# A change to a kernel

A Trainium2 kernel in raw Bass. Each change is traced through the code before it is run; then its result is given, and at the end why.

## The reference

~~~python
import numpy as np
import jax
import jax.numpy as jnp
def _softmax(x, axis=-1):
    return jax.nn.softmax(x, axis=axis)
def _gelu(x):
    return jax.nn.gelu(x, approximate=True)
def _silu(x):
    return jax.nn.silu(x)
def _sigmoid(x):
    return jax.nn.sigmoid(x)
def _layernorm(x, axis=-1, eps=1e-05):
    m = jnp.mean(x, axis=axis, keepdims=True)
    v = jnp.var(x, axis=axis, keepdims=True)
    return (x - m) / jnp.sqrt(v + eps)
def _scatter_add(tgt, idx, src, axis=0):
    return tgt.at[idx].add(src)
def _segment_sum(src, seg, n):
    return jax.ops.segment_sum(src, seg, n)
kernel_name = 'mk_adj_preln_d1_adj_r2_539ac5'
def setup_inputs(seed: int=0):
    np.random.seed(seed)
    _w = jnp.asarray
    def _rec_inputs():
        import jax
        import jax.numpy as jnp
        _gk = jax.random.key(seed)
        x = -0.0002928 + 1 * jax.random.normal(jax.random.fold_in(_gk, 1), (4096, 256), jnp.float32)
        _a = jax.random.bernoulli(jax.random.fold_in(_gk, 2), 0.00390625, (4096, 4096))
        adj = _a.astype(jnp.int32)
        return (x, adj)
    x, adj = _rec_inputs()
    def _L0_gnn_setup():
        import jax, jax.numpy as jnp
        import numpy as np
        N = 4096
        IN_F = 256
        OUT_F = 256
        ALPHA = 0.2
        NEG_INF = -9000000000000000.0
        key = jax.random.key(seed)
        k1, k2, k3, k4, k5 = jax.random.split(key, 5)
        x = jax.random.normal(k1, (N, IN_F), dtype=jnp.float32)
        adj = jax.random.randint(k2, (N, N), 0, 2, dtype=jnp.int32)
        W = jax.random.normal(k3, (OUT_F, IN_F), dtype=jnp.float32) / np.sqrt(IN_F)
        a1 = jax.random.normal(k4, (OUT_F,), dtype=jnp.float32) / np.sqrt(2 * OUT_F)
        a2 = jax.random.normal(k5, (OUT_F,), dtype=jnp.float32) / np.sqrt(2 * OUT_F)
        return {'x': x, 'adj': adj, 'W': W, 'a1': a1, 'a2': a2}
    _L0_gnn_all = _L0_gnn_setup()
    _L0_gnn_in = {k: v for k, v in _L0_gnn_all.items() if k in ('W', 'a1', 'a2')}
    del _L0_gnn_all
    return {'x': x, 'adj': adj, 'L0_gnn_W': _L0_gnn_in['W'], 'L0_gnn_a1': _L0_gnn_in['a1'], 'L0_gnn_a2': _L0_gnn_in['a2']}
def reference(x, adj, L0_gnn_W, L0_gnn_a1, L0_gnn_a2):
    import jax
    import jax.numpy as jnp
    def _L0_gnn_ref(x, adj, W, a1, a2):
        import jax, jax.numpy as jnp
        import numpy as np
        N = 4096
        IN_F = 256
        OUT_F = 256
        ALPHA = 0.2
        NEG_INF = -9000000000000000.0
        h = x @ W.T
        src = h @ a1
        dst = h @ a2
        e = jax.nn.leaky_relu(src[:, None] + dst[None, :], negative_slope=ALPHA)
        e = jnp.where(adj == 0, jnp.float32(NEG_INF), e)
        attention = jax.nn.softmax(e, axis=1)
        h_prime = attention @ h
        return h_prime
    h = jnp.maximum(_layernorm(x, axis=-1), 0.0)
    x = x + _L0_gnn_ref(h, adj, L0_gnn_W, L0_gnn_a1, L0_gnn_a2)
    return x
_drawn_inputs = setup_inputs
def setup_inputs(seed=0):
    import zlib
    import numpy as np
    out = dict(_drawn_inputs(seed))
    spreads = {}
    factors = {'L0_gnn_a1': 4.192}
    for name, (base, spread) in spreads.items():
        noise = np.random.default_rng([zlib.crc32(name.encode()), seed]).standard_normal(out[name].shape)
        drawn = base * np.exp(spread * noise) if base else spread * noise
        out[name] = jnp.asarray(drawn.astype(out[name].dtype))
    for name, factor in factors.items():
        out[name] = (out[name] * factor).astype(out[name].dtype)
    return out
~~~

## The kernel

This version passes the check below. Parts that the changes do not touch are left out, as marked.

~~~python
import concourse.bass as bass
from concourse import mybir
from contextlib import ExitStack
import math
def gat_layer(nc, x, adj, adj_t, w, w_t, a1, a2, out):
    fp32, fp16, u32 = mybir.dt.float32, mybir.dt.float16, mybir.dt.uint32
    ALU, ACT, AX = mybir.AluOpType, mybir.ActivationFunctionType, mybir.AxisListType
    P = 128
    N, F = x.shape
    T = N // P
    KC = F // P
    FW = F + 2
    FD = F + 1
    EPS = 1e-5
    W_PARTS = (slice(0, F), slice(F, FW))
    RB = 8
    NG = T // RB
    WG = RB * P
    HALF = RB // 2
    U = 8
    Q = T // U
    R = 4
    AHEAD = 2
    LATE = 2
    SOON = T - LATE
    BUSY_START, BUSY_SUMS, BUSY_SPLIT, BUSY_FIRST = 5, 1, 1, 1
    XB = 4
    CT = 512 // P
    CW = CT * P
    PARTS = {0: ((0, 2), (2, 4), (4, 6), (6, 8)), 1: ((0, 4), (4, 8))}
    LOW_PARTS = {0: ((0, 4), (4, 8)), 1: ((0, 4), (4, 8))}
    SPREAD_AFTER = {RB - 1: (0, 0), RB: (0, 1), RB + 2: (1, 0), RB + 4: (1, 1)}
    X_CHUNKS = [(0, 2), (2, 4)] + [(a, a + XB) for a in range(XB, T, XB)]
    BATCHES = [(a, a + 2) for a in range(0, 2 * XB, 2)] + [(a, a + XB) for a in range(2 * XB, T, XB)]
    BATCH_OF = {t: m for m, (a, b) in enumerate(BATCHES) for t in range(a, b)}
    BY_VECTOR = [0, 2]
    BY_SCALAR = [1, 3] + list(range(4, T, 2))
    BY_GPSIMD = list(range(5, T, 2))
    VD = 3
    EARLY_V = U + 1
    V_AFTER = {27: (3, 4, 5), 31: tuple(range(6, EARLY_V))}
    RN = 8
    HN_UP = 2.0 ** 11
    W_UP = 2.0 ** 15
    P_UP = 2.0 ** 15
    H_DOWN = 2.0 ** -15
    ONE_UP = 2.0 ** 14
    DEN_LOW = 2.0 ** -6 * P_UP * ONE_UP
    DEN_TINY = 1e-30
    NEG_INF = -9e15
    SLOPE = 0.2
    GC = 4
    H_UP = HN_UP * W_UP * H_DOWN
    NORM_TINY = 1e-36
    ctx = ExitStack()
    with ctx:
        def sb(name, shape, dt=fp32):
            return ctx.enter_context(nc.sbuf_tensor(name, shape, dt))
        def sem(name):
            return ctx.enter_context(nc.semaphore(name))
        x_sb = sb("x_sb", [P, T, F])
        h_sb = sb("h_sb", [P, T, FW])
        v_sb = sb("v_sb", [P, T, 2, F + 2], fp16)
        c_row = sb("c_row", [P, N])
# ... lines 65 to 77 left out
        squares = sb("squares", [P, KC, F])
        squares_a = sb("squares_a", [P, 2 * KC])
        sumsq = sb("sumsq", [P, 2])
        norms = sb("norms", [P, 2])
        w_scale = sb("w_scale", [P, 2])
        wa_scale = sb("wa_scale", [P, 1])
        wa_norm = sb("wa_norm", [P, 1])
        norm_tiny = sb("norm_tiny", [P, 1])
        w1_hi = sb("w1_hi", [P, KC, P], fp16)
        w1_lo = sb("w1_lo", [P, KC, P], fp16)
        w2_hi = sb("w2_hi", [P, KC, P], fp16)
        w2_lo = sb("w2_lo", [P, KC, P], fp16)
        exp_scale = sb("exp_scale", [P, 5])
        exp_bias = sb("exp_bias", [P, 1])
        den_scale = sb("den_scale", [P, 1])
        stats = sb("stats", [P, T, nc.vector.BN_STATS_DIM])
        moments = sb("moments", [P, T, 2])
        eps_sb = sb("eps_sb", [P, 1])
        std = sb("std", [P, T])
        rstd = sb("rstd", [P, T])
        shift = sb("shift", [P, T])
        hn_sb = sb("hn_sb", [P, RN, F])
        hnt_hi = sb("hnt_hi", [P, KC, R * P], fp16)
        hnt_lo = sb("hnt_lo", [P, KC, R * P], fp16)
        first_hi = sb("first_hi", [P, KC, WG], fp16)
        first_lo = sb("first_lo", [P, KC, WG], fp16)
        d_most = sb("d_most", [P, 1])
        d_up = sb("d_up", [P, 1])
        d_top = sb("d_top", [P, 1])
        gp_args = sb("gp_args", [P, 2, T])
        gp = sb("gp", [P, 2, T])
        g_col = gp[:, 0, :]
        p_scale = gp[:, 1, :]
        c_blocks = sb("c_blocks", [P, T])
        table_ready = sb("table_ready", [P, 1])
        c_col = sb("c_col", [P, T])
        warm = sb("warm", [P, 1])
        den = sb("den", [P, T])
        inv_den = sb("inv_den", [P, T])
        c_turned = sb("c_turned", [T, P])
        den_least = sb("den_least", [P, 1])
        den_low = sb("den_low", [P, 1])
        den_is_low = sb("den_is_low", [P, 1])
        plain_needed = sb("plain_needed", [1, 1], mybir.dt.int32)
        unit = sb("unit", [P, 1])
        s_col = sb("s_col", [P, T])
        d_col = sb("d_col", [P, T])
        row_max = sb("row_max", [P, 2])
        row_sum = sb("row_sum", [P, 1])
        row_inv = sb("row_inv", [P, 2])
        c_flat = nc.dram_tensor("c_flat", [T, P], fp32, kind="Internal").ap()
        ps = ctx.enter_context(nc.psum_tensor("ps", [P, 8, 512], fp32))
        bank_w, bank_n, bank_d, bank_s = 0, 1, 0, 2
        bank_h = 6
        banks_t = (4, 5, 1)
        TB = len(banks_t)
        a_turned = ps[:, bank_h + 1, 0:2 * KC]
        wa_in_psum = ps[:, bank_w, 0:2 * KC].rearrange("p (c n) -> p c n", c=KC)
        x_loaded = [sem(f"x_loaded{m}") for m in range(len(X_CHUNKS))]
        a_loaded = sem("a_loaded")
        a_all_turned = sem("a_all_turned")
        a_kept = sem("a_kept")
        norm_tiny_ready = sem("norm_tiny_ready")
        wa_scale_ready = sem("wa_scale_ready")
        pool_step = sem("pool_step")
        scales_ready = sem("scales_ready")
        w_nat_loaded = sem("w_nat_loaded")
        w_t_loaded = sem("w_t_loaded")
# ... lines 146 to 162 left out
        shift_ready = sem("shift_ready")
        hn_vector_ready = sem("hn_vector_ready")
        hn_scalar_ready = sem("hn_scalar_ready")
        hn_gpsimd_ready = sem("hn_gpsimd_ready")
        hn_turned = sem("hn_turned")
        hnt_hi_ready = sem("hnt_hi_ready")
        hnt_lo_ready = sem("hnt_lo_ready")
        h_done = sem("h_done")
        h_kept = sem("h_kept")
        d_part_ready = sem("d_part_ready")
        d_turned = sem("d_turned")
        c_bias_ready = sem("c_bias_ready")
        gp_args_ready = sem("gp_args_ready")
        w2_ready = sem("w2_ready")
        part_lo_ready = sem("part_lo_ready")
        v_hi_pool = sem("v_hi_pool")
        v_hi_early = sem("v_hi_early")
        last_but_one_kept = sem("last_but_one_kept")
        c_exp_ready = sem("c_exp_ready")
        c_col_ready = sem("c_col_ready")
        s_spread = sem("s_spread")
        gp_ready = sem("gp_ready")
        v_hi_ready = sem("v_hi_ready")
        v_lo_ready = sem("v_lo_ready")
        v_ones_ready = sem("v_ones_ready")
        weights_ready = sem("weights_ready")
        p_hi_ready = sem("p_hi_ready")
        p_lo_ready = sem("p_lo_ready")
        slot_free = sem("slot_free")
        rows_done = sem("rows_done")
        rows_kept = sem("rows_kept")
        den_ready = sem("den_ready")
        inv_den_ready = sem("inv_den_ready")
        out_ready = sem("out_ready")
# ... lines 197 to 230 left out
        def turned(part, t):
            ring, first = (hnt_hi, first_hi) if part == "hi" else (hnt_lo, first_lo)
            return first[:, :, t * P:(t + 1) * P] if t < RB else ring[:, :, t % R * P:(t % R + 1) * P]
        def parts_of(table, t, m):
            k0, k1 = table[t][m]
            return slice(k0 * P, k1 * P), m == len(table[t]) - 1, sum(len(table[i]) - 1 for i in range(t)) + m + 1
        def in_chunks(bank):
            return ps[:, bank, 0:F].rearrange("p (c n) -> p c n", c=KC)
# ... lines 239 to 244 left out
            def load_edges(u, t, g):
                sp.dma_start(adj_sb[:, u % R, :], edges[bass.ds(t * P, P), bass.ds(g * WG, WG)])\
                  .then_inc(adj_loaded[u % R], 16)
            def load_tiles(g, q, first):
                for u in range(U):
                    if u >= R or not first:
                        sp.wait_ge(weights_ready, g * T + q * U + (u - R + 1))
                    load_edges(u, q * U + u, g)
            load_tiles(0, 0, True)
            def load_c(g):
                sp.dma_start(c_row[:, g * WG:(g + 1) * WG],
                             c_flat.rearrange("t p -> (t p)")[g * WG:(g + 1) * WG].partition_broadcast(P))\
                  .then_inc(c_row_loaded, 16)
# ... lines 258 to 285 left out
        def _(pool):
# ... lines 287 to 294 left out
            for t in BY_GPSIMD:
# ... lines 296 to 298 left out
                nc.gpsimd.tensor_scalar(hn_sb[:, t % RN, :], x_sb[:, t, :], moments[:, t, 0:1], rstd[:, t:t + 1],
                                        ALU.subtract, ALU.mult).then_inc(hn_gpsimd_ready, 1)
                if t == BY_GPSIMD[0]:
                    pool.wait_ge(w_hi_ready, 2)
# ... lines 303 to 306 left out
                if t == BY_GPSIMD[3]:
                    nc.gpsimd.tensor_copy(w2_hi[:], w_hi[:, :, F + 1:FW].to_broadcast([P, KC, P])).then_inc(w2_ready, 1)
                if t == BY_GPSIMD[4]:
                    nc.gpsimd.tensor_copy(w2_lo[:], w_lo[:, :, F + 1:FW].to_broadcast([P, KC, P])).then_inc(w2_ready, 1)
                for e in V_AFTER.get(t, ()):
                    pool.wait_ge(h_kept, e + 1)
                    nc.gpsimd.tensor_copy(v_sb[:, e, 0, 0:F], h_sb[:, e, 0:F]).then_inc(v_hi_pool, 1)
                if t == BY_GPSIMD[2]:
                    pool.wait_ge(norms_ready, 1)
                    nc.gpsimd.tensor_scalar(wa_norm[:], norms[:, 0:1], norms[:, 1:2], W_UP ** 2, ALU.mult, ALU.mult)\
                        .then_inc(pool_step, 1)
                    pool.wait_ge(pool_step, 1)
                    for n, factor in enumerate((-0.8, 0.8, 0.2, -0.2, -0.8 * H_DOWN)):
                        nc.gpsimd.tensor_scalar(exp_scale[:, n:n + 1], wa_norm[:], factor / H_UP, None, ALU.mult)\
                            .then_inc(scales_ready, 1)
                    pool.wait_ge(w_scale_ready, 1)
                    nc.gpsimd.tensor_scalar(den_scale[:], w_scale[:, 0:1], H_UP / ONE_UP / W_UP, None, ALU.mult)\
                        .then_inc(scales_ready, 1)
                    nc.gpsimd.tensor_scalar(den_low[:], w_scale[:, 0:1], DEN_LOW * H_UP / ONE_UP / W_UP, None, ALU.mult)\
                        .then_inc(scales_ready, 1)
            pool.wait_ge(c_blocks_ready, 1)
            for b in range(P // T):
                pool.dma_start(c_flat[:, b * T:(b + 1) * T], c_blocks[b * T:(b + 1) * T, :]).then_inc(c_flat_stored, 16)
            with pool.Fori(0, NG - 1) as g:
                for k in range(RB):
# ... lines 332 to 338 left out
        def _(act):
            def std_of(m):
                t0, t1 = BATCHES[m]
                act.wait_ge(moments_ready, t1)
                nc.scalar.activation(std[:, t0:t1], moments[:, t0:t1, 1], ACT.Sqrt,
                                     bias=eps_sb[:, 0:1], scale=HN_UP ** -2).then_inc(std_ready, 1)
            def keep_h(t):
                act.wait_ge(h_done, t + 1)
                nc.scalar.activation(h_sb[:, t, :], ps[:, bank_h + t % 2, 0:FW], ACT.Copy, scale=H_DOWN)\
                    .then_inc(h_kept, 1)
            def normalise(t):
                act.wait_ge(shift_ready, BATCH_OF[t] + 1)
                if t >= RN:
                    act.wait_ge(hn_turned, t - RN + 1)
                nc.scalar.activation(hn_sb[:, t % RN, :], x_sb[:, t, :], ACT.Identity, bias=shift[:, t:t + 1],
                                     scale=rstd[:, t:t + 1]).then_inc(hn_scalar_ready, 1)
            for n, a in enumerate((a1, a2)):
                act.dma_start(a_rows[n * KC:(n + 1) * KC, :], a.rearrange("(c p) -> c p", p=P)).then_inc(a_loaded, 16)
            act.dma_start(w_f[:, :, 0:F], w_tv).then_inc(w_t_loaded, 16)
            def split_hn_hi(t):
                act.wait_ge(hn_turned, t + 1)
                if t >= R:
                    act.wait_ge(h_done, t - R + 1)
                nc.scalar.activation(turned("hi", t), in_chunks(banks_t[t % TB]), ACT.Relu).then_inc(hnt_hi_ready, 1)
            act.wait_ge(consts_ready, 2)
            nc.scalar.activation(warm[:], eps_sb[:], ACT.Sqrt)
# ... lines 365 to 371 left out
            act.wait_ge(norm_tiny_ready, 1)
            nc.scalar.activation(norms[:], ps[:, bank_n, 0:2], ACT.Sqrt, bias=norm_tiny[:, 0:1], scale=W_UP ** -2)\
                .then_inc(norms_ready, 1)
            act.wait_ge(w_t_loaded, 16)
            act.wait_ge(w_scale_ready, 1)
            nc.scalar.activation(w_hi[:, :, 0:F], w_f[:, :, 0:F], ACT.Copy, scale=w_scale[:, 0:1]).then_inc(w_hi_ready, 1)
            std_of(1)
            act.wait_ge(wa_done, 1)
            act.wait_ge(wa_scale_ready, 1)
            nc.scalar.activation(w_hi[:, :, F:FW], wa_in_psum, ACT.Copy, scale=wa_scale[:, 0:1]).then_inc(w_hi_ready, 1)
            normalise(1)
            split_hn_hi(0)
# ... lines 384 to 464 left out
            keep_h(28)
            split_hn_hi(31)
            keep_h(29)
            nc.scalar.activation(table_ready[:], eps_sb[:], ACT.Exp)
            def values_hi(t):
                nc.scalar.activation(v_sb[:, bass.ds(t, 1), 0, 0:F], h_sb[:, bass.ds(t, 1), 0:F], ACT.Copy)\
                    .then_inc(v_hi_ready, 1)
            def exp_c(m):
                k0, k1 = PARTS[0][m]
                bank, column = bank_s + k0 // CT, k0 % CT * P
                act.wait_ge(s_spread, k0 // CT + 1)
                nc.scalar.activation(c_row[:, k0 * P:k1 * P], ps[:, bank, column:column + (k1 - k0) * P], ACT.Exp,
                                     bias=exp_bias[:, 0:1], scale=exp_scale[:, 4:5]).then_inc(c_exp_ready, 1)
            def hi_part(t, m):
                part, last, count = parts_of(PARTS, t, m)
                if last:
                    act.wait_ge(weights_ready, t + 1)
                else:
                    act.wait_ge(part_weights_ready, count)
                nc.scalar.activation(p_hi[:, t, part], p_sb[:, t, part], ACT.Copy, scale=p_scale[:, t:t + 1])\
                    .then_inc(p_hi_ready if last else part_hi_ready, 1)
            def exp_gp(tiles, n):
                act.wait_ge(gp_args_ready, n)
                nc.scalar.activation(gp[:, :, tiles], gp_args[:, :, tiles], ACT.Exp).then_inc(gp_ready, 1)
            act.wait_ge(c_bias_ready, 1)
            exp_c(0)
            exp_gp(slice(0, SOON), 1)
            exp_c(1)
            exp_c(2)
            act.wait_ge(gp_ready, 1)
            hi_part(0, 0)
            exp_c(3)
            hi_part(0, 1)
            hi_part(0, 2)
            keep_h(T - 1)
            hi_part(0, 3)
            hi_part(1, 0)
            hi_part(1, 1)
            exp_gp(slice(SOON, T), 2)
            act.wait_ge(h_kept, T - 1)
            act.wait_ge(last_but_one_kept, 1)
            nc.scalar.activation(c_col[:], h_sb[:, :, F], ACT.Exp, bias=exp_bias[:, 0:1], scale=exp_scale[:, 0:1])\
                .then_inc(c_col_ready, 1)
            act.wait_ge(gp_ready, 2)
            def split_hi(u, t, n):
                act.wait_ge(weights_ready, n + (u + 1))
                act.wait_ge(slot_free, n + (u + 1))
                nc.scalar.activation(p_hi[:, u % R, :], p_sb[:, u % R, :], ACT.Copy, scale=p_scale[:, bass.ds(t, 1)])\
                    .then_inc(p_hi_ready, 1)
            def keep_rows(g):
                for k in range(RB):
                    act.wait_ge(rows_free, g * RB + (k + 1))
                    act.wait_ge(rows_done, g * RB + (k + 1))
                    nc.scalar.activation(rows_sb[:, k, :], ps[:, k, 0:FD], ACT.Copy).then_inc(rows_kept, 1)
                act.sem_inc(slot_free, 1)
            for t in range(2, T):
                if EARLY_V <= t + 1 < T:
                    values_hi(t + 1)
                split_hi(t % U, t, t // U * U)
            def tiles_later(g, ahead):
                for u in range(U):
                    if u == ahead:
                        keep_rows(g - 1)
                    split_hi(u, u, g * T)
                with act.Fori(1, Q) as q:
                    for u in range(U):
                        split_hi(u, q * U + u, g * T + q * U)
# ... lines 532 to 536 left out
            with act.If(needed > 0):
                act.wait_ge(d_col_turned, 1)
                nc.scalar.activation(c_turned[:], ps[0:T, 0, 0:P], ACT.Copy).then_inc(d_row_kept, 1)
                with act.Fori(0, T) as b:
                    act.wait_ge(scores_ready, b + 1)
                    nc.scalar.activation(scores, scores, ACT.Exp, bias=row_max[:, 1:2], accum_out=row_sum[:])\
                        .then_inc(exp_ready, 1)
        @block.vector
        def _(dve):
            steps = [0]
            def link(instruction):
                steps[0] += 1
                instruction.then_inc(dve_step, 1)
                dve.wait_ge(dve_step, steps[0])
            def stats_of(t):
                for m, (t0, _) in enumerate(X_CHUNKS):
                    if t == t0:
                        dve.wait_ge(x_loaded[m], 16)
                nc.vector.bn_stats(stats[:, t, :], x_sb[:, t, :]).then_inc(stats_ready, 1)
            def gather(t):
                dve.wait_ge(stats_ready, t + 1)
                nc.vector.bn_aggr(moments[:, t, :], stats[:, t, :]).then_inc(moments_ready, 1)
            def rstd_of(m):
                dve.wait_ge(std_ready, m + 1)
                batch = slice(*BATCHES[m])
                nc.vector.reciprocal(rstd[:, batch], std[:, batch]).then_inc(rstd_ready, 1)
                dve.wait_ge(rstd_ready, m + 1)
                nc.vector.scalar_tensor_tensor(out=shift[:, batch], in0=moments[:, batch, 0], scalar=-1.0,
                                               in1=rstd[:, batch], op0=ALU.mult, op1=ALU.mult).then_inc(shift_ready, 1)
            def split_hn_lo(t):
                dve.wait_ge(hnt_hi_ready, t + 1)
                nc.vector.scalar_tensor_tensor(out=turned("lo", t), in0=in_chunks(banks_t[t % TB]), scalar=0.0,
                                               in1=turned("hi", t), op0=ALU.max, op1=ALU.subtract)\
                    .then_inc(hnt_lo_ready, 1)
            def normalise(t):
                if t >= RN:
                    dve.wait_ge(hn_turned, t - RN + 1)
                nc.vector.tensor_scalar(hn_sb[:, t % RN, :], x_sb[:, t, :], moments[:, t, 0:1], rstd[:, t:t + 1],
                                        ALU.subtract, ALU.mult).then_inc(hn_vector_ready, 1)
            def value_hi(t):
                dve.wait_ge(h_kept, t + 1)
                nc.vector.tensor_copy(v_sb[:, t, 0, 0:F], h_sb[:, t, 0:F]).then_inc(v_hi_early, 1)
            def value_lo(t):
                if t < VD:
                    dve.wait_ge(v_hi_early, t + 1)
                else:
                    dve.wait_ge(v_hi_pool, t - VD + 1)
                nc.vector.tensor_tensor(v_sb[:, t, 1, 0:F], h_sb[:, t, 0:F], v_sb[:, t, 0, 0:F], ALU.subtract)\
                    .then_inc(v_lo_ready, 1)
# ... lines 586 to 599 left out
            nc.vector.scalar_tensor_tensor(out=wa_scale[:], in0=w_scale[:, 0:1], scalar=1 / W_UP, in1=w_scale[:, 1:2],
                                           op0=ALU.mult, op1=ALU.mult).then_inc(wa_scale_ready, 1)
            normalise(0)
            stats_of(4)
            rstd_of(1)
            dve.wait_ge(w_hi_ready, 1)
            nc.vector.scalar_tensor_tensor(out=w_lo[:, :, 0:F], in0=w_f[:, :, 0:F], scalar=w_scale[:, 0:1],
                                           in1=w_hi[:, :, 0:F], op0=ALU.mult, op1=ALU.subtract).then_inc(w_lo_ready, 1)
            dve.wait_ge(wa_scale_ready, 1)
            dve.wait_ge(w_hi_ready, 2)
            nc.vector.scalar_tensor_tensor(out=w_lo[:, :, F:FW], in0=wa_in_psum, scalar=wa_scale[:, 0:1],
                                           in1=w_hi[:, :, F:FW], op0=ALU.mult, op1=ALU.subtract).then_inc(w_lo_ready, 1)
            normalise(2)
            split_hn_lo(0)
# ... lines 614 to 675 left out
            rstd_of(7)
            value_hi(0)
            split_hn_lo(16)
            split_hn_lo(17)
# ... lines 680 to 683 left out
            gather(27)
            value_hi(1)
            split_hn_lo(18)
            rstd_of(8)
            stats_of(28)
            value_hi(2)
            split_hn_lo(19)
            split_hn_lo(20)
            value_lo(0)
            split_hn_lo(21)
            stats_of(29)
            stats_of(30)
            gather(28)
            value_lo(1)
            split_hn_lo(22)
            gather(29)
            stats_of(31)
            split_hn_lo(23)
            gather(30)
            split_hn_lo(24)
            gather(31)
            rstd_of(9)
            split_hn_lo(25)
            value_lo(2)
            split_hn_lo(26)
            value_lo(3)
            split_hn_lo(27)
            value_lo(4)
            split_hn_lo(28)
            split_hn_lo(29)
            value_lo(5)
            split_hn_lo(30)
            split_hn_lo(31)
            dve.wait_ge(h_kept, SOON - 1)
            link(nc.vector.tensor_reduce(d_most[:], h_sb[:, 0:SOON - 1, F + 1], AX.X, ALU.max))
            dve.wait_ge(h_kept, SOON)
            nc.vector.tensor_scalar(d_up[:], h_sb[:, SOON - 1, F + 1:FW], d_most[:, 0:1], 1 / H_DOWN, ALU.max, ALU.mult)\
                .then_inc(d_part_ready, 1)
            value_lo(6)
            dve.wait_ge(d_turned, 1)
            link(nc.vector.tensor_reduce(d_top[:], ps[:, bank_d, 0:(LATE + 1) * P], AX.X, ALU.max))
            dve.wait_ge(scales_ready, 7)
            nc.vector.tensor_scalar(exp_bias[:], d_top[:], exp_scale[:, 4:5], None, ALU.mult).then_inc(c_bias_ready, 1)
            def args(tiles):
                link(nc.vector.tensor_scalar(gp_args[:, 0, tiles], h_sb[:, tiles, F + 1], exp_scale[:, 1:2],
                                             exp_bias[:, 0:1], ALU.mult, ALU.add))
                nc.vector.tensor_scalar(gp_args[:, 1, tiles], gp_args[:, 0, tiles], 0.25, math.log(P_UP), ALU.mult, ALU.add)\
                    .then_inc(gp_args_ready, 1)
            dve.wait_ge(c_bias_ready, 1)
            args(slice(0, SOON))
            dve.wait_ge(h_done, T - 1)
            nc.vector.tensor_scalar(h_sb[:, T - 2, :], ps[:, bank_h + (T - 2) % 2, 0:FW], H_DOWN, None, ALU.mult)\
                .then_inc(last_but_one_kept, 1)
            def values_lo(t, n):
                dve.wait_ge(v_hi_ready, n)
                nc.vector.tensor_tensor(v_sb[:, bass.ds(t, 1), 1, 0:F], h_sb[:, bass.ds(t, 1), 0:F],
                                        v_sb[:, bass.ds(t, 1), 0, 0:F], ALU.subtract).then_inc(v_lo_ready, 1)
            def weights_part(t, m):
                part, last, _ = parts_of(PARTS, t, m)
                if t == 0:
                    dve.wait_ge(c_exp_ready, m + 1)
                if m == 0:
                    dve.wait_ge(gp_ready, 1)
                    dve.wait_ge(adj_loaded[t], 16)
                nc.vector.scalar_tensor_tensor(out=p_sb[:, t, part], in0=c_row[:, part], scalar=g_col[:, t:t + 1],
                                               in1=adj_sb[:, t, part], op0=ALU.max, op1=ALU.min)\
                    .then_inc(weights_ready if last else part_weights_ready, 1)
            def low_part(t, m):
                part, last, count = parts_of(LOW_PARTS, t, m)
                k1 = LOW_PARTS[t][m][1]
                if last:
                    dve.wait_ge(p_hi_ready, t + 1)
                else:
                    n = [i for i, (_, e) in enumerate(PARTS[t]) if e == k1][0]
                    dve.wait_ge(part_hi_ready, parts_of(PARTS, t, n)[2])
                nc.vector.scalar_tensor_tensor(out=p_lo[:, t, part], in0=p_sb[:, t, part], scalar=p_scale[:, t:t + 1],
                                               in1=p_hi[:, t, part], op0=ALU.mult, op1=ALU.subtract)\
                    .then_inc(p_lo_ready if last else part_lo_ready, 1)
            def edge_weights(u, t, loads, g):
                dve.wait_ge(adj_loaded[u % R], loads)
                nc.vector.scalar_tensor_tensor(out=p_sb[:, u % R, :], in0=c_row[:, bass.ds(g * WG, WG)],
                                               scalar=g_col[:, bass.ds(t, 1)], in1=adj_sb[:, u % R, :],
                                               op0=ALU.max, op1=ALU.min).then_inc(weights_ready, 1)
            def split_lo(u, t, n):
                dve.wait_ge(p_hi_ready, n + (u + 1))
                nc.vector.scalar_tensor_tensor(out=p_lo[:, u % R, :], in0=p_sb[:, u % R, :], scalar=p_scale[:, bass.ds(t, 1)],
                                               in1=p_hi[:, u % R, :], op0=ALU.mult, op1=ALU.subtract)\
                    .then_inc(p_lo_ready, 1)
            def inverses(g, half):
                a = half * HALF
                dve.wait_ge(rows_kept, g * RB + (a + HALF))
                nc.vector.tensor_scalar(den[:, bass.ds(g * RB + a, HALF)], rows_sb[:, a:a + HALF, F], den_scale[:, 0:1],
                                        DEN_TINY, ALU.mult, ALU.max).then_inc(den_ready, 1)
                dve.wait_ge(den_ready, g * 2 + (half + 1))
                nc.vector.reciprocal(inv_den[:, bass.ds(g * RB + a, HALF)], den[:, bass.ds(g * RB + a, HALF)])\
                    .then_inc(inv_den_ready, 1)
                dve.wait_ge(inv_den_ready, g * 2 + (half + 1))
            def rows_out(g, k):
                b = g * RB + k
                nc.vector.scalar_tensor_tensor(out=rows_sb[:, k:k + 1, 0:F], in0=rows_sb[:, k:k + 1, 0:F],
                                               scalar=inv_den[:, bass.ds(b, 1)], in1=x_sb[:, bass.ds(b, 1), :],
                                               op0=ALU.mult, op1=ALU.add).then_inc(out_ready, 1)
            def tiles(g, q, first):
                for u in range(U):
                    edge_weights(u, q * U + u, g * (32 * Q) + q * 32 + 16 * (u // R + 1), g)
                    if u > 0 or not first:
                        split_lo(u - 1, q * U + (u - 1), g * T + q * U)
                    if first and AHEAD < u <= AHEAD + RB // 2:
                        if (u - AHEAD - 1) % 2 == 0:
                            inverses(g - 1, (u - AHEAD - 1) // 2)
                        for k in range(2 * (u - AHEAD - 1), 2 * (u - AHEAD)):
                            rows_out(g - 1, k)
            for m in range(len(PARTS[0])):
                weights_part(0, m)
            weights_part(1, 0)
            low_part(0, 0)
            low_part(0, 1)
            weights_part(1, 1)
            value_lo(7)
            value_lo(8)
            dve.wait_ge(h_kept, T - 1)
            dve.wait_ge(last_but_one_kept, 1)
            args(slice(SOON, T))
            edge_weights(2, 2, 16, 0)
            low_part(1, 0)
            low_part(1, 1)
            for t in range(3, T):
                u, n = t % U, t // U * U
                edge_weights(u, t, t // U * 32 + 16 * (u // R + 1), 0)
                if t >= EARLY_V:
                    values_lo(t, t + 1 - EARLY_V)
                split_lo(u - 1, t - 1, n)
                if t == 3:
                    dve.wait_ge(gp_ready, 2)
                    dve.wait_ge(c_col_ready, 1)
                    nc.vector.transpose(c_blocks[:], c_col[:]).then_inc(c_blocks_ready, 1)
            split_lo(U - 1, T - 1, T - U)
            dve.wait_ge(c_row_loaded, 16 * (NG - 1))
            with dve.Fori(1, NG) as g:
                tiles(g, 0, True)
                with dve.Fori(1, Q) as q:
                    tiles(g, q, False)
                split_lo(U - 1, T - 1, g * T + (T - U))
            for k in range(0, RB, 2):
                b = (NG - 1) * RB + k
                dve.wait_ge(rows_done, b + 2)
                link(nc.vector.tensor_scalar(den[:, b:b + 2], ps[:, k:k + 2, F], den_scale[:, 0:1], DEN_TINY,
                                             ALU.mult, ALU.max))
                link(nc.vector.reciprocal(inv_den[:, b:b + 2], den[:, b:b + 2]))
                if k == 0:
                    dve.wait_ge(rows_free, (NG - 1) * RB + RB)
                for n in (0, 1):
                    nc.vector.scalar_tensor_tensor(out=rows_sb[:, k + n, 0:F], in0=ps[:, k + n, 0:F],
                                                   scalar=inv_den[:, b + n:b + n + 1], in1=x_sb[:, b + n, :],
                                                   op0=ALU.mult, op1=ALU.add).then_inc(out_ready, 1)
            link(nc.vector.tensor_reduce(den_least[:], den[:], AX.X, ALU.min))
            nc.vector.tensor_tensor(den_is_low[:], den_least[:], den_low[:], ALU.is_lt).then_inc(low_ready, 1)
            dve.wait_ge(low_counted, 1)
            nc.vector.tensor_scalar(plain_needed[:], ps[0:1, 0, 0:1], 1.0, None, ALU.min).then_inc(plain_known, 1)
            dve.wait_ge(plain_known, 1)
            needed = dve.value_load(plain_needed[0:1, 0:1], min_val=0, max_val=1)
            with dve.If(needed > 0):
                link(nc.vector.tensor_scalar(unit[:], wa_norm[:], 1.0 / H_UP, None, ALU.mult))
                nc.vector.tensor_scalar(d_col[:], h_sb[:, :, F + 1], unit[:, 0:1], None, ALU.mult).then_inc(d_col_ready, 1)
                link(nc.vector.tensor_scalar(s_col[:], h_sb[:, :, F], unit[:, 0:1], None, ALU.mult))
                dve.wait_ge(stores_complete, 1)
                dve.wait_ge(d_row_loaded, 16)
                SCORE_STEPS = 8
                with dve.Fori(0, T) as b:
                    def ordered(step, instruction):
                        instruction.then_inc(score_step, 1)
                        dve.wait_ge(score_step, b * SCORE_STEPS + (step + 1))
                    ordered(0, nc.vector.tensor_scalar(scores, d_row[:], s_col[:, bass.ds(b, 1)], None, ALU.add))
                    ordered(1, nc.vector.scalar_tensor_tensor(out=scores, in0=scores, scalar=SLOPE, in1=scores,
                                                              op0=ALU.mult, op1=ALU.max))
                    dve.wait_ge(adj_rows_loaded, b * 16 + 16)
                    ordered(2, nc.vector.scalar_tensor_tensor(out=scores, in0=adj_rows, scalar=0.0, in1=scores,
                                                              op0=ALU.not_equal, op1=ALU.mult))
                    ordered(3, nc.vector.tensor_scalar(masks, adj_rows, 0.0, NEG_INF, ALU.is_equal, ALU.mult))
                    ordered(4, nc.vector.tensor_tensor(scores, scores, masks, ALU.add))
                    ordered(5, nc.vector.tensor_reduce(row_max[:, 0:1], scores, AX.X, ALU.max))
                    nc.vector.tensor_scalar(row_max[:, 1:2], row_max[:, 0:1], -1.0, None, ALU.mult)\
                        .then_inc(scores_ready, 1)
                    for n in range(T // GC):
# ... lines 868 to 881 left out
        def _(pe):
            pe.sem_inc(slot_free, R)
            def keep_busy(bank, count):
                for _ in range(count):
                    nc.tensor.matmul(ps[:, bank, 0:P], ones[:], ones[:], start=True, stop=True)
# ... lines 887 to 894 left out
            for c in range(KC):
# ... lines 896 to 898 left out
                if c == 0:
                    pe.wait_ge(sumsq_ready, 2)
                    nc.tensor.matmul(ps[:, bank_n, 0:2], ones[:], sumsq[:], start=True, stop=True).then_inc(sumsq_summed, 1)
            last.then_inc(wa_done, 1)
            keep_busy(bank_h, BUSY_SPLIT)
            def turn(t):
                for tiles_of, ready in ((BY_VECTOR, hn_vector_ready), (BY_SCALAR, hn_scalar_ready),
                                        (BY_GPSIMD, hn_gpsimd_ready)):
                    if t in tiles_of:
                        pe.wait_ge(ready, tiles_of.index(t) + 1)
                if t >= TB:
                    pe.wait_ge(hnt_lo_ready, t - TB + 1)
                for c in range(KC):
                    last = nc.tensor.transpose(ps[:, banks_t[t % TB], c * P:(c + 1) * P],
                                               hn_sb[:, t % RN, c * P:(c + 1) * P], ident[:])
                last.then_inc(hn_turned, 1)
            def project(t):
                pe.wait_ge(hnt_hi_ready, t + 1)
                if t >= 2:
                    pe.wait_ge(h_kept, t - 1)
                o = ps[:, bank_h + t % 2, 0:FW]
                if t == 0:
# ... lines 921 to 932 left out
            def spread_s(m, c):
                part = slice(m * CW, (m + 1) * CW)
                last_chunk = c == KC - 1
                nc.tensor.matmul(ps[:, bank_s + m, :], w1_hi[:, c, :], first_hi[:, c, part], start=(c == 0), stop=False)
                nc.tensor.matmul(ps[:, bank_s + m, :], w1_lo[:, c, :], first_hi[:, c, part], start=False, stop=False)
                last = nc.tensor.matmul(ps[:, bank_s + m, :], w1_hi[:, c, :], first_lo[:, c, part],
                                        start=False, stop=last_chunk)
                if last_chunk:
                    last.then_inc(s_spread, 1)
            def spread_d():
                pe.wait_ge(w2_ready, 2)
                pe.wait_ge(hnt_lo_ready, T)
                part = slice(SOON % R * P, (SOON % R + LATE) * P)
                o = ps[:, bank_d, 0:LATE * P]
                for c in range(KC):
                    nc.tensor.matmul(o, w2_hi[:, c, :], hnt_hi[:, c, part], start=(c == 0), stop=False)
                    nc.tensor.matmul(o, w2_lo[:, c, :], hnt_hi[:, c, part], start=False, stop=False)
                    nc.tensor.matmul(o, w2_hi[:, c, :], hnt_lo[:, c, part], start=False, stop=(c == KC - 1))
                pe.wait_ge(d_part_ready, 1)
                nc.tensor.transpose(ps[:, bank_d, LATE * P:(LATE + 1) * P], d_up[:, 0:1].to_broadcast([P, P]), ident[:])\
                  .then_inc(d_turned, 1)
# ... lines 954 to 968 left out
            def product(u, t, k, part, v, start, stop):
                width = F if v else FD
                return nc.tensor.matmul(ps[:, k, 0:width], part[:, u % R, k * P:(k + 1) * P],
                                        v_sb[:, bass.ds(t, 1), v, 0:width],
                                        start=start, stop=stop, skip_group_check=True)
            def sums(u, t, n, g, first):
                pe.wait_ge(p_hi_ready, n + (u + 1))
                for k in range(RB):
                    if first:
                        pe.wait_ge(rows_kept, (g - 1) * RB + (k + 1))
                    product(u, t, k, p_hi, 0, first, False)
                    product(u, t, k, p_hi, 1, False, False)
                pe.wait_ge(p_lo_ready, n + (u + 1))
                for k in range(RB):
                    done = product(u, t, k, p_lo, 0, False, False)
                done.then_inc(slot_free, 1)
            def sums_in_parts(t):
                for m, (k0, k1) in enumerate(PARTS[t]):
# ... lines 987 to 991 left out
                    for k in range(k0, k1):
                        if t == 0 and k == bank_h:
                            pe.wait_ge(last_but_one_kept, 1)
                        if t == 0 and k == bank_h + 1:
                            pe.wait_ge(h_kept, T - 1)
                        product(t, t, k, p_hi, 0, t == 0, False)
                        product(t, t, k, p_hi, 1, False, False)
# ... lines 999 to 1007 left out
            def last_sums(t, n, closing):
                pe.wait_ge(p_lo_ready, n + U)
                for k in range(RB):
                    for u in range(U - closing, U):
                        product(u, t + u, k, p_hi, 0, False, False)
                        product(u, t + u, k, p_hi, 1, False, False)
                        done = product(u, t + u, k, p_lo, 0, False, u == U - 1)
                        if u < U - 1 and k == RB - 1:
                            done.then_inc(slot_free, 1)
                    done.then_inc(rows_done, 1)
            def tiles(g, q, first, last):
                n = g * T + q * U
                for u in range(U - 2 if last else U):
                    sums(u, q * U + u, n, g, first and u == 0)
                if last:
                    last_sums(q * U, n, 2)
            def group(g):
                tiles(g, 0, True, False)
                with pe.Fori(1, Q - 1) as q:
                    tiles(g, q, False, False)
                tiles(g, Q - 1, False, True)
            pe.wait_ge(v_ones_ready, 1)
            def first_group(q, closing):
                for u in range(U - closing):
                    pe.wait_ge(v_lo_ready, q * U + (u + 1))
                    sums(u, q * U + u, q * U, 0, False)
# ... lines 1034 to 1054 left out
                    def turn_weights(n):
                        for c in range(GC):
                            j = (n * GC + c) * P
                            last = nc.tensor.transpose(ps[:, 1 + n % 2, c * P:(c + 1) * P], scores[:, j:j + P], ident[:])
                        last.then_inc(weights_turned, 1)
# ... lines 1060 to 1071 left out
def kernel(x, adj, L0_gnn_W, L0_gnn_a1, L0_gnn_a2):
# ... lines 1073 to 1086 left out
    args = [nc.dram_tensor(name, a.shape, mybir.dt.from_np(a.dtype), kind="ExternalInput").ap()
            for name, a in arrays.items()]
    out = nc.dram_tensor("out", arrays["x"].shape, mybir.dt.float32, kind="ExternalOutput").ap()
# ... lines 1090 to 1092 left out
~~~

## The check

Each version is built for the chip and then run in the instruction-level simulator with its race detector on. The run must end, and the outputs must be finite and agree with the reference within bounds. A version can fail by a data race, a semaphore race, a deadlock, NaN or inf, wrong values, a read of memory that it has not written, or a refusal by the build. The simulator fills memory that was never written with NaN and refuses most reads of bytes that still belong to an earlier tile.

## Change 1, to the kernel above

~~~diff
--- before.py
+++ after.py
@@ -36,9 +36,9 @@
     BY_VECTOR = [0, 2]
     BY_SCALAR = [1, 3] + list(range(4, T, 2))
     BY_GPSIMD = list(range(5, T, 2))
-    VD = 3
+    VD = 4
     EARLY_V = U + 1
-    V_AFTER = {27: (3, 4, 5), 31: tuple(range(6, EARLY_V))}
+    V_AFTER = {T - 1: tuple(range(VD, EARLY_V))}
     RN = 8
     HN_UP = 2.0 ** 11
     W_UP = 2.0 ** 15
@@ -87,7 +87,7 @@
         w1_lo = sb("w1_lo", [P, KC, P], fp16)
         w2_hi = sb("w2_hi", [P, KC, P], fp16)
         w2_lo = sb("w2_lo", [P, KC, P], fp16)
-        exp_scale = sb("exp_scale", [P, 5])
+        exp_scale = sb("exp_scale", [P, 4])
         exp_bias = sb("exp_bias", [P, 1])
         den_scale = sb("den_scale", [P, 1])
         stats = sb("stats", [P, T, nc.vector.BN_STATS_DIM])
@@ -102,9 +102,9 @@
         first_hi = sb("first_hi", [P, KC, WG], fp16)
         first_lo = sb("first_lo", [P, KC, WG], fp16)
         d_most = sb("d_most", [P, 1])
+        scale_bias = sb("scale_bias", [P, 1])
         d_up = sb("d_up", [P, 1])
         d_top = sb("d_top", [P, 1])
-        gp_args = sb("gp_args", [P, 2, T])
         gp = sb("gp", [P, 2, T])
         g_col = gp[:, 0, :]
         p_scale = gp[:, 1, :]
@@ -172,7 +172,7 @@
         d_part_ready = sem("d_part_ready")
         d_turned = sem("d_turned")
         c_bias_ready = sem("c_bias_ready")
-        gp_args_ready = sem("gp_args_ready")
+        scale_bias_ready = sem("scale_bias_ready")
         w2_ready = sem("w2_ready")
         part_lo_ready = sem("part_lo_ready")
         v_hi_pool = sem("v_hi_pool")
@@ -181,7 +181,8 @@
         c_exp_ready = sem("c_exp_ready")
         c_col_ready = sem("c_col_ready")
         s_spread = sem("s_spread")
-        gp_ready = sem("gp_ready")
+        g_ready = sem("g_ready")
+        p_scale_ready = sem("p_scale_ready")
         v_hi_ready = sem("v_hi_ready")
         v_lo_ready = sem("v_lo_ready")
         v_ones_ready = sem("v_ones_ready")
@@ -316,7 +317,7 @@
                     nc.gpsimd.tensor_scalar(wa_norm[:], norms[:, 0:1], norms[:, 1:2], W_UP ** 2, ALU.mult, ALU.mult)\
                         .then_inc(pool_step, 1)
                     pool.wait_ge(pool_step, 1)
-                    for n, factor in enumerate((-0.8, 0.8, 0.2, -0.2, -0.8 * H_DOWN)):
+                    for n, factor in enumerate((-0.8, 0.8, 0.2, -0.8 * H_DOWN)):
                         nc.gpsimd.tensor_scalar(exp_scale[:, n:n + 1], wa_norm[:], factor / H_UP, None, ALU.mult)\
                             .then_inc(scales_ready, 1)
                     pool.wait_ge(w_scale_ready, 1)
@@ -474,7 +475,7 @@
                 bank, column = bank_s + k0 // CT, k0 % CT * P
                 act.wait_ge(s_spread, k0 // CT + 1)
                 nc.scalar.activation(c_row[:, k0 * P:k1 * P], ps[:, bank, column:column + (k1 - k0) * P], ACT.Exp,
-                                     bias=exp_bias[:, 0:1], scale=exp_scale[:, 4:5]).then_inc(c_exp_ready, 1)
+                                     bias=exp_bias[:, 0:1], scale=exp_scale[:, 3:4]).then_inc(c_exp_ready, 1)
             def hi_part(t, m):
                 part, last, count = parts_of(PARTS, t, m)
                 if last:
@@ -483,29 +484,36 @@
                     act.wait_ge(part_weights_ready, count)
                 nc.scalar.activation(p_hi[:, t, part], p_sb[:, t, part], ACT.Copy, scale=p_scale[:, t:t + 1])\
                     .then_inc(p_hi_ready if last else part_hi_ready, 1)
-            def exp_gp(tiles, n):
-                act.wait_ge(gp_args_ready, n)
-                nc.scalar.activation(gp[:, :, tiles], gp_args[:, :, tiles], ACT.Exp).then_inc(gp_ready, 1)
+            def exp_g(tiles):
+                nc.scalar.activation(g_col[:, tiles], h_sb[:, tiles, F + 1], ACT.Exp, bias=exp_bias[:, 0:1],
+                                     scale=exp_scale[:, 1:2]).then_inc(g_ready, 1)
+            def exp_p_scale(tiles):
+                nc.scalar.activation(p_scale[:, tiles], h_sb[:, tiles, F + 1], ACT.Exp, bias=scale_bias[:, 0:1],
+                                     scale=exp_scale[:, 2:3]).then_inc(p_scale_ready, 1)
+            act.wait_ge(h_kept, SOON)
             act.wait_ge(c_bias_ready, 1)
+            exp_g(slice(0, SOON))
             exp_c(0)
-            exp_gp(slice(0, SOON), 1)
+            act.wait_ge(scale_bias_ready, 1)
+            exp_p_scale(slice(0, SOON))
             exp_c(1)
+            act.wait_ge(p_scale_ready, 1)
+            hi_part(0, 0)
             exp_c(2)
-            act.wait_ge(gp_ready, 1)
-            hi_part(0, 0)
+            hi_part(0, 1)
             exp_c(3)
-            hi_part(0, 1)
             hi_part(0, 2)
             keep_h(T - 1)
             hi_part(0, 3)
             hi_part(1, 0)
             hi_part(1, 1)
-            exp_gp(slice(SOON, T), 2)
             act.wait_ge(h_kept, T - 1)
             act.wait_ge(last_but_one_kept, 1)
+            exp_g(slice(SOON, T))
+            exp_p_scale(slice(SOON, T))
             nc.scalar.activation(c_col[:], h_sb[:, :, F], ACT.Exp, bias=exp_bias[:, 0:1], scale=exp_scale[:, 0:1])\
                 .then_inc(c_col_ready, 1)
-            act.wait_ge(gp_ready, 2)
+            act.wait_ge(p_scale_ready, 2)
             def split_hi(u, t, n):
                 act.wait_ge(weights_ready, n + (u + 1))
                 act.wait_ge(slot_free, n + (u + 1))
@@ -706,14 +714,15 @@
             split_hn_lo(25)
             value_lo(2)
             split_hn_lo(26)
+            value_hi(3)
+            split_hn_lo(27)
             value_lo(3)
-            split_hn_lo(27)
-            value_lo(4)
             split_hn_lo(28)
             split_hn_lo(29)
-            value_lo(5)
+            value_lo(4)
             split_hn_lo(30)
             split_hn_lo(31)
+            value_lo(5)
             dve.wait_ge(h_kept, SOON - 1)
             link(nc.vector.tensor_reduce(d_most[:], h_sb[:, 0:SOON - 1, F + 1], AX.X, ALU.max))
             dve.wait_ge(h_kept, SOON)
@@ -722,15 +731,11 @@
             value_lo(6)
             dve.wait_ge(d_turned, 1)
             link(nc.vector.tensor_reduce(d_top[:], ps[:, bank_d, 0:(LATE + 1) * P], AX.X, ALU.max))
-            dve.wait_ge(scales_ready, 7)
-            nc.vector.tensor_scalar(exp_bias[:], d_top[:], exp_scale[:, 4:5], None, ALU.mult).then_inc(c_bias_ready, 1)
-            def args(tiles):
-                link(nc.vector.tensor_scalar(gp_args[:, 0, tiles], h_sb[:, tiles, F + 1], exp_scale[:, 1:2],
-                                             exp_bias[:, 0:1], ALU.mult, ALU.add))
-                nc.vector.tensor_scalar(gp_args[:, 1, tiles], gp_args[:, 0, tiles], 0.25, math.log(P_UP), ALU.mult, ALU.add)\
-                    .then_inc(gp_args_ready, 1)
+            dve.wait_ge(scales_ready, 6)
+            nc.vector.tensor_scalar(exp_bias[:], d_top[:], exp_scale[:, 3:4], None, ALU.mult).then_inc(c_bias_ready, 1)
             dve.wait_ge(c_bias_ready, 1)
-            args(slice(0, SOON))
+            nc.vector.tensor_scalar(scale_bias[:], exp_bias[:], 0.25, math.log(P_UP), ALU.mult, ALU.add)\
+                .then_inc(scale_bias_ready, 1)
             dve.wait_ge(h_done, T - 1)
             nc.vector.tensor_scalar(h_sb[:, T - 2, :], ps[:, bank_h + (T - 2) % 2, 0:FW], H_DOWN, None, ALU.mult)\
                 .then_inc(last_but_one_kept, 1)
@@ -743,7 +748,7 @@
                 if t == 0:
                     dve.wait_ge(c_exp_ready, m + 1)
                 if m == 0:
-                    dve.wait_ge(gp_ready, 1)
+                    dve.wait_ge(g_ready, 1)
                     dve.wait_ge(adj_loaded[t], 16)
                 nc.vector.scalar_tensor_tensor(out=p_sb[:, t, part], in0=c_row[:, part], scalar=g_col[:, t:t + 1],
                                                in1=adj_sb[:, t, part], op0=ALU.max, op1=ALU.min)\
@@ -796,14 +801,12 @@
             for m in range(len(PARTS[0])):
                 weights_part(0, m)
             weights_part(1, 0)
+            dve.wait_ge(p_scale_ready, 1)
             low_part(0, 0)
             low_part(0, 1)
             weights_part(1, 1)
             value_lo(7)
             value_lo(8)
-            dve.wait_ge(h_kept, T - 1)
-            dve.wait_ge(last_but_one_kept, 1)
-            args(slice(SOON, T))
             edge_weights(2, 2, 16, 0)
             low_part(1, 0)
             low_part(1, 1)
@@ -814,7 +817,8 @@
                     values_lo(t, t + 1 - EARLY_V)
                 split_lo(u - 1, t - 1, n)
                 if t == 3:
-                    dve.wait_ge(gp_ready, 2)
+                    dve.wait_ge(g_ready, 2)
+                    dve.wait_ge(p_scale_ready, 2)
                     dve.wait_ge(c_col_ready, 1)
                     nc.vector.transpose(c_blocks[:], c_col[:]).then_inc(c_blocks_ready, 1)
             split_lo(U - 1, T - 1, T - U)
~~~

### Trace

1. Hunks in order.
- `VD` 3→4 and `V_AFTER` becomes {31: (4..8)}: Pool/Vector copies of `v_sb` hi, `v_hi_pool`, `v_hi_early`.
- `exp_scale` [P,5]→[P,4]. `scale_bias` [P,1] added, `gp_args` removed.
- Semaphores: `gp_args_ready`→`scale_bias_ready`; `gp_ready`→`g_ready`, `p_scale_ready`.
- Pool factors: -0.2 dropped, so the `H_DOWN` column moves from 4 to 3.
- ACT: `exp_c` uses column 3. `exp_gp` splits into `exp_g` and `exp_p_scale`, fed from `h_sb`. The order of `exp_c` and `hi_part` changes, touching PSUM banks 2 and 3.
- DVE: `value_hi(3)` added, `value_lo` calls moved, `scales_ready` wait 7→6, `args` removed, `scale_bias` computed.
- DVE: waits on `g_ready` and `p_scale_ready`. Waits on `h_kept` T-1 and `last_but_one_kept` removed.

2. Do the value copies still count right? T = 32 and `EARLY_V` = 9. `value_hi(0..3)` takes `v_hi_early` to 4, and `value_lo(3)` waits for 4. Pool copies e = 4..8 after t = 31, giving `v_hi_pool` 1..5. `value_lo(t)` waits t-3: 1 for t = 4, 3 for t = 6, 5 for t = 8. Tile 9 onward comes from `values_hi(t + 1)` starting at t = 8, with `v_hi_ready` 1, and `values_lo(9, 1)` matches. No tile is missed or doubled, and `v_lo_ready` still rises in tile order.

3. Can these waits form a cycle? `value_hi(3)` needs `h_kept` 4. It follows `split_hn_lo(26)`, which needs `hnt_hi_ready` 27. `split_hn_hi(26)` waited `h_done` 23, and `project(22)` waited `h_kept` 21, so 4 is long reached. `value_lo(4)` needs Pool past tile 31. The DVE has already issued `gather(31)` and `rstd_of(9)`. The printed ring rule at `RN` = 8 wants `hn_turned` 24, and `turn(23)` needs only `hnt_lo_ready` 21. Pool's own wait lines are partly left out. The copy of e = 8 wants `h_kept` 9. Nothing printed closes a cycle.

4. Scale columns: 0 is -0.8, 1 is 0.8, 2 is 0.2, 3 is -0.8·`H_DOWN`. Column 3 feeds both `exp_bias` and `exp_c`, whose inputs are the unscaled PSUM values, as before. Increments are 4 + 2 = 6, matching the wait of 6. The old exponent was 0.25·(0.8d + bias) + log(P_UP). The new one is 0.2d + (0.25·bias + log(P_UP)), which is equal. The values agree.

5. New ACT operands: `exp_g(slice(0, 30))` reads `h_sb` tiles 0..29. `keep_h(29)` is the thirtieth `h_kept`, and `act.wait_ge(h_kept, SOON)` covers it. `exp_bias` is covered by `c_bias_ready`, `scale_bias` by `scale_bias_ready`. The DVE waits `c_bias_ready` before reading `exp_bias`. The Trainium skill's ScalarE page allows [128,1] pointer operands for scale and bias, and fp32 SBUF strided input is also used by `c_col`. Tiles 30 and 31 are read after `h_kept` 31 and `last_but_one_kept` 1.

6. Readers of `gp`: `weights_part` waits `g_ready` 1 for columns 0 and 1. `hi_part` and `low_part` follow `p_scale_ready` 1. Columns 30 and 31 are used by the DVE only after t = 3 waited both at 2, and ACT waits `p_scale_ready` 2 before `split_hi`. All are ordered.

7. The DVE waits removed with `args`: does a later DVE read of `h_sb[:, 31]` lose its order? `values_lo(31)` waits `v_hi_ready` 23, which ACT raises after its own `h_kept` T-1 wait. Tile 30 is the DVE's own write, and ACT waited `last_but_one_kept` before raising `v_hi_ready`. The order is carried transitively.

8. Liveness of the new ACT order. `exp_c(0)` makes `c_exp_ready` 1, so `weights_part(0, 0)` can run, then `hi_part(0, 0)` after `exp_c(1)`. `hi_part(0, 1)` needs `part_weights_ready` 2, from `weights_part(0, 1)` with `c_exp_ready` 2, already issued. `hi_part(0, 2)` needs `c_exp_ready` 3, from `exp_c(2)`. `hi_part(0, 3)` needs `weights_ready` 1, fed by `exp_c(3)`. No deadlock.

9. Which PSUM banks does the swapped order expose? `bank_s` = 2 and `CT` = 4. In `exp_c(m)`, `bank, column = bank_s + k0 // CT, k0 % CT * P`.
- m = 0: bank 2, columns 0..255.
- m = 1: bank 2, columns 256..511.
- m = 2: bank 3, columns 0..255.
- m = 3: k0 = 6, bank 3, columns 256..511.
The first row-sum group writes bank k: `product(t, t, k, p_hi, 0, t == 0, False)` targets `ps[:, k, 0:width]`. Part m = 0 of tile 0 writes banks 0 and 1, part m = 1 writes banks 2 and 3.

10. Before the change ACT issued `exp_c(3)` and then `hi_part(0, 1)`. `part_hi_ready` reaching 2 thus meant that all reads of banks 2 and 3 were behind it on the FIFO ACT queue. After the change the sequence is `exp_c(2)`, `hi_part(0, 1)`, `exp_c(3)`. `part_hi_ready` is 2 while `exp_c(3)` still has to read bank 3, columns 256..511. With k = 3, PE then writes bank 3, columns 0..255 with v 0, `start=True`, and then again with v 1; the first is `FD` = 257 columns wide when v is 0, so it reaches column 256 too. That column is byte-for-byte shared with `exp_c(3)`'s input. It is both a same-bank conflict and an overwrite of a score.

11. Does another wait hold PE back? The printed waits in the k loop cover only `bank_h` and `bank_h + 1`: `last_but_one_kept` and `h_kept` T-1. `h_kept` 31 comes from `keep_h(T - 1)`, after `exp_c(3)`, but PE meets it only at k = 7. `last_but_one_kept` is a DVE increment before `weights_part(0, 0)`. `s_spread` is PE's own. `v_lo_ready` at tile 0 was raised long before. The head of `sums_in_parts` is left out, five lines; a wait on `c_exp_ready` 4 there cannot be excluded, though nothing printed on PE names `c_exp_ready`. The old ACT order made one unnecessary.

12. Timing cannot close it. After `hi_part(0, 1)` completes, PE can start four matmuls on banks 2 and 3 while ACT starts a 256-column read of bank 3. The PSUM page of the Trainium skill says two engines on one bank and quadrant at once raise `PSUM_COLLISION`, even at disjoint columns. The matmul's `start` in bank 3 also discards the spread result at column 256 if it wins.

13. Remaining places: `exp_c(1)` stays before `hi_part(0, 0)`, so bank 2 is safe; `hi_part(0, 0)` releases only banks 0 and 1, and bank 0's `d_top` read precedes `c_bias_ready`. Weighing all: counts, scales and waits close; the unordered PE write of bank 3 against `exp_c(3)` does not. It exists on every schedule as a missing order, and precedes any wrong value. The forecast is a data race on PSUM bank 3, with the unseen head of `sums_in_parts` as the remaining doubt.

Verdict before the run: it fails with a data race (chance of passing: 8 in 100).

### Result

The version failed with a data race.

~~~text
PsumBankConflict: PSUM bank conflict (core 0): PE WRITE(ps) and the earlier Activation READ(ps) both use PSUM bank 3, partitions 0-31, and nothing orders them: the earlier instruction is Activation instruction #106 and engine PE is only synchronized with Activation instructions through #105.
Prior Instruction I-746 : ACT Activation wait:S[s_spread]>=2 out=[dt.float32@c_row_set+768:[[4096, 128], [1, 256]]] in=[dt.float32@ps_set+1792:[[4096, 128], [1, 256]], dt.float32@exp_bias_set:[[1, 128], [1, 1]], dt.float32@exp_scale_set+3:[[4, 128], [1, 1]], 0] func=ActivationFunctionType.Exp  update:S[c_exp_ready]++1
Current Instruction I-2642 :  PE Matmult out=[dt.float32@ps_set+1536:[[4096, 128], [1, 257]]] in=[dt.float16@v_sb_set:[[16512, 128], [1, 257]], dt.float16@p_hi_set+384:[[4096, 128], [1, 128]]] start_tensor_calc=True stop_tensor_calc=False tile_size=(128, 128) tile_position=(0, 0) 
~~~

## Trying a fix

Step 10 found this. Input `ps_set+1792`, bank 3 column 256, identifies Activation #106 as `exp_c(3)`; PE, synchronized only through #105, writes 257 columns from `ps_set+1536`. PE must await `c_exp_ready` 4 before k = 3, which keeps the change's ACT order.

~~~diff
--- before.py
+++ after.py
@@ -995,4 +995,6 @@
                         pe.wait_ge(part_hi_ready, count)
                     for k in range(k0, k1):
+                        if t == 0 and k == bank_s + 1:
+                            pe.wait_ge(c_exp_ready, len(PARTS[0]))
                         if t == 0 and k == bank_h:
                             pe.wait_ge(last_but_one_kept, 1)
~~~

The fourth `c_exp_ready` increment is the completion of `exp_c(3)`, so every score read of bank 3 precedes the first product there. `exp_c(3)` needs only `s_spread` 2, issued earlier on PE, so no cycle arises. The count stops at 4, and bank 2 is already covered by the order before `hi_part(0, 0)`. The remaining risk is a second fault hidden behind this one, but the other new waits and counts close. Chance of passing: 90 in 100.

The patched version passed the check.

The pass confirms that the bank 3 conflict is closed and no second fault shows in the simulator; the patched version was not run on a chip. "`exp_c(3)` needs only `s_spread` 2" is false: on ACT it also stands behind `hi_part(0, 1)`, which waits for `part_weights_ready` 2. The wait cures the fault and gives up the overlap of block 3's products with `exp_c(3)`. Moving `exp_c(3)` back before `hi_part(0, 1)` would also do.

## Why change 1 failed

The deciding rule is the skill's bank × quadrant rule: a PE write and an ACT read of one PSUM bank and quadrant need an order between them, even at disjoint columns. In the passing kernel `exp_c(3)` preceded `hi_part(0, 1)` on ACT, so the `part_hi_ready` increment that released blocks 2 and 3 covered the read. A chip could be harmed too: the overlap can give wrong reads, and the write can overwrite a score.

The trace in hindsight. Steps 9 and 10 decided it. Step 10 first says PE "writes bank 3, columns 0..255 with v 0"; the true range is columns 0 to 256, as the same step then states. Step 3 says that `turn(23)` "needs only `hnt_lo_ready` 21"; it also waits for `hn_gpsimd_ready` 10, which Pool raises for tile 23 before it reaches tile 31, so this wait closes no cycle. These counts recompute correctly: `scales_ready` 6, `v_hi_pool` 5, `v_hi_ready` 23. Step 11 left the unprinted head of `sums_in_parts` open; the message settles it, since nothing there orders PE behind `exp_c(3)`. The trace named no separate second fault, and the closed steps on `g_ready`, `p_scale_ready` and the value copies agree with the patched version, which keeps those lines and passed.

To carry over. When a reorder moves a PSUM read past an increment on the same engine, list which banks and quadrants the waiter on that increment may write. If the moved read touches one of them, it needs another order before that write, such as the wait on `c_exp_ready` here.
